# A change to a kernel

A Trainium2 kernel in raw Bass. Each change is traced through the code before it is run; then its result is given, and at the end why.

## The inputs

From the reference program:

~~~python
kernel_name = 'mk_recurrent_d1_jaxref_r2_96d178'
~~~

The reference program's inputs, by name, type and shape:

~~~text
L0_attn_x: float32 [8, 1024, 512]
L0_attn_local_qkv_w: float32 [512, 384]
L0_attn_sparse_qkv_w: float32 [512, 384]
L0_attn_memory_bank: float32 [64, 128]
L0_attn_memory_proj_w: float32 [512, 128]
L0_attn_mem_out_w: float32 [256, 128]
L0_attn_mem_out_b: float32 [128]
L0_attn_pred_in_w: float32 [512, 128]
L0_attn_pred_in_b: float32 [128]
L0_attn_pred1_w: float32 [128, 256]
L0_attn_pred1_b: float32 [256]
L0_attn_pred2_w: float32 [256, 128]
L0_attn_pred2_b: float32 [128]
L0_attn_warboss_w: float32 [512, 512]
L0_attn_warboss_b: float32 [512]
L0_ffn_w1: float32 [512, 2048]
L0_ffn_b1: float32 [2048]
L0_ffn_w2: float32 [2048, 512]
L0_ffn_b2: float32 [512]
~~~

## The kernel

This version passes the check below. Parts that the changes do not touch are left out, as marked.

~~~python
from contextlib import ExitStack
import concourse.bass as bass
from concourse import mybir
F32 = mybir.dt.float32
F32R = mybir.dt.float32r
I32 = mybir.dt.int32
ALU = mybir.AluOpType
ACT = mybir.ActivationFunctionType
AX_X = mybir.AxisListType.X
P = 128
B, S, D = 8, 1024, 512
HD, MEM = 128, 64
WIDTH = 2048
KT = D // P
HALF = 512
TILES = S // P
HTILES = HALF // P
CH = WIDTH // P
TOPK = max(1, int(S * 0.1))
ROUNDS = (TOPK + 7) // 8
ROUNDS_S = (TOPK // 2 + 7) // 8
SCALE = HD ** -0.5
EPS = 1e-5
LOWEST, HIGHEST = -3.0e38, 3.0e38
RSQRT_SEED = float(0x5F3759DF)
NEWTON = 3
LO_ROW = 32
MP, PI, QL, QS, KL, KS, VL, VS = range(8)
JOBS = ["mp", "pi", "ql", "ms", "p1a", "p1b", "qs", "wt", "kl", "ret", "p2", "ks",
        "mo", "tr0", "tr1", "tr2", "tr3", "v01", "v23"]
NJ = len(JOBS)
BANKS = 8
U_KS, U_KL, U_VL, U_VS = 0, 2, 4, 6
T_QL, T_QS, T_MEM, T_PRED = range(4)
def wait_alone(eng, sem, value, passed):
    eng.wait_ge(sem, value)
    eng.sem_inc(passed, 1)
def product(nc, out, w_hi, w_lo, x_hi, x_lo, first, last):
    nc.tensor.matmul(out, w_hi, x_hi, start=first, stop=False)
    nc.tensor.matmul(out, w_hi, x_lo, start=False, stop=False)
    return nc.tensor.matmul(out, w_lo, x_hi, start=False, stop=last)
def build(nc, x, w, out):
    xnT_d = nc.dram_tensor("xnT_scratch", [2 * B, P, KT, HALF], F32)
    kv_d = nc.dram_tensor("kv_scratch", [B, P, 8, HALF], F32)
    tile_d = nc.dram_tensor("tile_scratch", [B * TILES, P, 4, P], F32)
    with ExitStack() as outer:
        def sb(name, shape, dt):
            return outer.enter_context(nc.sbuf_tensor(name, shape, dt))
        ident = sb("ident", [P, P], F32)
        ww_hi = sb("ww_hi", [P, KT, D], F32R)
        ww_lo = sb("ww_lo", [P, KT, D], F32R)
        rows = sb("rows", [P, D], F32R)
        pick = sb("pick", [P, 2, P], F32R)
        w2 = sb("w2", [P, CH, D], F32)
        b1 = sb("b1", [P, CH], F32)
        stage1(nc, x, w, xnT_d, kv_d, tile_d, ident, ww_hi, ww_lo, rows, pick, w2, b1)
        stage2(nc, x, w, xnT_d, kv_d, tile_d, ident, ww_hi, ww_lo, rows, pick, w2, b1, out)
def stage1(nc, x, w, xnT_d, kv_d, tile_d, ident, ww_hi, ww_lo, rows, pick, w2, b1):
    XP, PIN, WT, RET = range(4)
    LO = ["xp", "pin", "wt", "gelu", "ret"]
    KV_SLOT = {"ks": 0, "kl": 1}
    PER = 2 * NJ
    SM_LOADS = 9
    CONSTS = 7
    WK_LOADS = 4
    with ExitStack() as ctx:
        def sb(name, shape, dt):
            return ctx.enter_context(nc.sbuf_tensor(name, shape, dt))
        def sem(name):
            return ctx.enter_context(nc.semaphore(name))
        wp_hi = sb("wp_hi", [P, KT, 8 * P], F32R)
        wp_lo = sb("wp_lo", [P, KT, 8 * P], F32R)
        staged = w2[:, :, :].rearrange("p c n -> p (c n)")
        wp = staged[:, 0:KT * 8 * P].rearrange("p (k n) -> p k n", k=KT)
        ww = staged[:, KT * 8 * P:KT * 8 * P + KT * D].rearrange("p (k n) -> p k n", k=KT)
        sm = sb("sm", [P, 7, P], F32)
        sm_hi = sb("sm_hi", [P, 7, P], F32R)
        sm_lo = sb("sm_lo", [P, 7, P], F32R)
        bkT = sb("bkT", [P, MEM], F32)
        bkT_s = sb("bkT_s", [P, 2, MEM], F32R)
        pick32 = sb("pick32", [P, 2, P], F32)
        rows32 = sb("rows32", [P, D], F32)
        b_pi = sb("b_pi", [P, 1], F32)
        b_p1 = sb("b_p1", [P, 2], F32)
        b_p2 = sb("b_p2", [P, 1], F32)
        b_mo = sb("b_mo", [P, 1], F32)
        xin = sb("xin1", [P, HTILES, D], F32)
        stats = sb("stats", [P, HTILES, 6], F32)
# ... lines 89 to 95 left out
        xnT_lo = sb("xnT1_lo", [P, 2, KT, HALF], F32R)
        act32 = sb("act32", [P, 2, HALF], F32)
        act_hi = sb("act_hi", [P, 4, HALF], F32R)
        act_lo = sb("act_lo", [P, 4, HALF], F32R)
        gelu = sb("gelu", [P, 2, HALF], F32)
        gelu_hi = sb("gelu_hi", [P, 2, HALF], F32R)
        gelu_lo = sb("gelu_lo", [P, 2, HALF], F32R)
        nmx = sb("nmx", [P, HTILES], F32)
        esum = sb("esum", [P, HTILES], F32)
        mscore = sb("mscore", [P, HTILES, MEM], F32)
        einv = sb("einv", [P, HTILES], F32)
        we = sb("we", [P, HTILES, MEM], F32)
        tiles_out = sb("tiles_out", [P, HTILES, 4, P], F32)
        kv_out = sb("kv_out", [P, 4, HALF], F32)
        ps = ctx.enter_context(nc.psum_tensor("ps1", [P, BANKS, 512], F32))
        w_in = [sem(f"w_in{k}") for k in range(KT)]
        ww_in = sem("ww_in")
        sm_in = sem("sm_in")
        rows_in = sem("rows_in")
        w2_in = sem("w2_in")
        consts = sem("consts")
        w_h = sem("w_h")
        w_split = sem("w_split")
        rows_h = sem("rows_h")
        sm_split = sem("sm_split")
        bkT_ps = sem("bkT_ps")
        bkT_out = sem("bkT_out")
        bkT_split = sem("bkT_split")
        x_in = sem("x_in")
        ln_step = sem("ln_step")
        xn_ready = sem("xn_ready")
# ... lines 127 to 139 left out
        def done(n, name):
            return KT + n * NJ + JOBS.index(name) + 1
        def bank(hh, name):
            return (KT + hh * NJ + JOBS.index(name)) % BANKS
        def bank_free(b, hh, name):
            p = hh * NJ + JOBS.index(name)
            own = [q for q in range(-KT, p) if (q - p) % BANKS == 0]
            if isinstance(b, int):
                return KT + own[-1] + 1 if own else None
            near = max(q for q in range(p - BANKS - PER, p) if
                       (q >= 0 and (q - p) % BANKS == 0) or (q < 0 and (q + PER - p) % BANKS == 0))
            return KT + b * PER + near + 1
        def lo(n, name):
            return n * len(LO) + LO.index(name) + 1
        def first(n):
            return isinstance(n, int) and n == 0
        with nc.Block() as block:
            @block.sync
            def _(sp):
                lq, sq = w["local_qkv_w"], w["sparse_qkv_w"]
                sp.dma_start(xin[:, :, :], x[0, 0:HALF, :].rearrange("(t p) d -> p t d", p=P)).then_inc(x_in, 16)
                for k in range(KT):
                    r = slice(k * P, (k + 1) * P)
                    sp.dma_start(wp[:, k, 0:P], w["memory_proj_w"][r, :]).then_inc(w_in[k], 16)
                    sp.dma_start(wp[:, k, P:2 * P], w["pred_in_w"][r, :]).then_inc(w_in[k], 16)
                    pairs = wp[:, k, 2 * P:8 * P].rearrange("p (i h n) -> p i h n", h=2, n=P)
                    for head, weights in enumerate((lq, sq)):
                        sp.dma_start(pairs[:, :, head, :], weights[r, :].rearrange("p (i n) -> p i n", n=P))\
                            .then_inc(w_in[k], 16)
                sp.dma_start(ww[:, :, :], w["warboss_w"].rearrange("(k p) n -> p k n", p=P)).then_inc(ww_in, 16)
                sp.wait_ge(xn_ready, 1)
                sp.dma_start(xin[:, :, :], x[0, HALF:S, :].rearrange("(t p) d -> p t d", p=P)).then_inc(x_in, 16)
                sp.wait_ge(w_split, 2 * KT)
                sp.dma_start(w2[:, :, :], w["w2"].rearrange("(c p) n -> p c n", p=P)).then_inc(w2_in, 16)
                def steps(b):
                    for hh in range(2):
                        n = 2 * b + hh
                        nb = (b + 1) & (B - 1)
                        wait_alone(sp, xn_ready, n + 2, sp_passed)
                        sp.dma_start(xin[:, :, :],
                                     x[bass.ds(nb, 1), hh * HALF:(hh + 1) * HALF, :]
                                     .rearrange("a (t p) d -> p (a t) d", p=P)).then_inc(x_in, 16)
                        sp.wait_ge(bank_read, KT if first(n) else done(n - 1, "tr3"))
                        sp.dma_start(xnT_d[bass.ds(n, 1), :, :, :].rearrange("a p k n -> p (a k) n"),
                                     xnT[:, :, :]).then_inc(xnT_st, 16)
                        def store_kv(first_slot):
                            own = slice(first_slot, first_slot + 2)
                            sp.dma_start(kv_d[bass.ds(b, 1), :, :, :]
                                         .rearrange("a p (u h) n -> p (a u) h n", h=2)[:, own, hh, :],
                                         kv_out[:, own, :]).then_inc(kv_st, 16)
                        wait_alone(sp, bank_read, done(n, "ks"), sp_passed)
                        store_kv(0)
                        sp.wait_ge(bank_read, done(n, "mo"))
                        sp.dma_start(tile_d[bass.ds(n * HTILES, HTILES), :, :, :].rearrange("t p s n -> p t (s n)"),
                                     tiles_out[:, :, :, :].rearrange("p t s n -> p t (s n)")).then_inc(tiles_st, 16)
                        wait_alone(sp, bank_read, done(n, "v23"), sp_passed)
                        store_kv(2)
                steps(0)
                with sp.Fori(1, B) as b:
                    steps(b)
                sp.wait_ge(xnT_st, 16 * 2 * B)
                sp.wait_ge(kv_st, 16 * 4 * B)
                sp.wait_ge(tiles_st, 16 * 2 * B)
                sp.wait_ge(w2_in, 16)
            @block.gpsimd
            def _(pool):
                pool.memset(rows32[:, :], 0.0).then_inc(consts, 1)
                pool.wait_ge(consts, 1)
                pool.memset(sm[MEM:P, 6, :], 0.0).then_inc(consts, 1)
                pool.wait_ge(consts, 2)
                pool.memset(ident[:, :], 0.0).then_inc(consts, 1)
                pool.wait_ge(consts, 3)
                pool.memset(pick32[:, :, :], 0.0).then_inc(consts, 1)
                pool.wait_ge(consts, 4)
                pool.affine_select(out=ident[:, :], in_=ident[:, :], compare_op=ALU.not_equal, fill=1.0,
                                   base=0, pattern=[[-1, P]], channel_multiplier=1).then_inc(consts, 1)
                for i, row in enumerate((0, LO_ROW)):
                    pool.wait_ge(consts, 5 + i)
                    pool.affine_select(out=pick32[:, :, :], in_=pick32[:, :, :], compare_op=ALU.not_equal, fill=1.0,
                                       base=-row, pattern=[[-1, 2], [0, P]], channel_multiplier=1).then_inc(consts, 1)
                for k in range(2 * KT):
                    pool.wait_ge(w_h, k + 1)
                    lo_, src, hi = ((wp_lo[:, k, :], wp[:, k, :], wp_hi[:, k, :]) if k < KT else
                                    (ww_lo[:, k - KT, :], ww[:, k - KT, :], ww_hi[:, k - KT, :]))
                    pool.tensor_tensor(lo_, src, hi.bitcast(F32), ALU.subtract).then_inc(w_split, 1)
            @block.scalar
            def _(act):
                def column(name):
                    return w[name].rearrange("(p a) -> p a", a=1)
                act.dma_start(sm[:, 0:2, :], w["mem_out_w"].rearrange("(k p) n -> p k n", p=P)).then_inc(sm_in, 16)
                act.dma_start(sm[:, 2:4, :], w["pred1_w"].rearrange("p (k n) -> p k n", k=2)).then_inc(sm_in, 16)
                act.dma_start(sm[:, 4:6, :], w["pred2_w"].rearrange("(k p) n -> p k n", p=P)).then_inc(sm_in, 16)
                act.dma_start(sm[0:MEM, 6, :], w["memory_bank"]).then_inc(sm_in, 16)
                act.dma_start(b_pi[:, :], column("pred_in_b")).then_inc(sm_in, 16)
                act.dma_start(b_p2[:, :], column("pred2_b")).then_inc(sm_in, 16)
                act.dma_start(b_mo[:, :], column("mem_out_b")).then_inc(sm_in, 16)
                with nc.allow_non_contiguous_dma(reason="biases by column"):
                    act.dma_start(b_p1[:, :], w["pred1_b"].rearrange("(k p) -> p k", p=P)).then_inc(sm_in, 16)
                    act.dma_start(b1[:, :], w["b1"].rearrange("(k p) -> p k", p=P)).then_inc(sm_in, 16)
                act.wait_ge(consts, 1)
                for row, bias in ((0, "warboss_b"), (1, "b2"), (LO_ROW, "warboss_b"), (LO_ROW + 1, "b2")):
                    act.dma_start(rows32[row:row + 1, :], w[bias].rearrange("(a n) -> a n", a=1)).then_inc(rows_in, 16)
                for k in range(KT):
                    act.wait_ge(w_in[k], 16 * WK_LOADS)
                    nc.scalar.activation(wp_hi[:, k, :], wp[:, k, :], ACT.Copy).then_inc(w_h, 1)
                act.wait_ge(bkT_ps, 1)
                nc.scalar.activation(bkT[:, :], ps[:, BANKS - 1, 0:MEM], ACT.Copy)
                nc.scalar.activation(bkT_s[:, 0, :], ps[:, BANKS - 1, 0:MEM], ACT.Copy).then_inc(bkT_out, 1)
                act.wait_ge(sm_in, 16 * SM_LOADS)
                for k in range(KT):
                    act.wait_ge(job_done, k + 1)
                    nc.scalar.activation(xnT[:, k, :], ps[:, k, :], ACT.Copy)
                    nc.scalar.activation(xnT_hi[:, 0, k, :], ps[:, k, :], ACT.Copy).then_inc(bank_read, 1)
                act.wait_ge(ww_in, 16)
                for k in range(KT):
                    nc.scalar.activation(ww_hi[:, k, :], ww[:, k, :], ACT.Copy).then_inc(w_h, 1)
                def steps(b):
                    for hh in range(2):
                        n = 2 * b + hh
                        for name in JOBS:
                            src = ps[:, bank(hh, name), :]
                            act.wait_ge(job_done, done(n, name))
                            if name == "mp":
                                nc.scalar.activation(act32[:, XP, :], src, ACT.Copy)
                                last = nc.scalar.activation(act_hi[:, XP, :], src, ACT.Copy)
                            elif name == "pi":
                                nc.scalar.activation(act32[:, PIN, :], src, ACT.Identity, bias=b_pi[:, :])
                                last = nc.scalar.activation(act_hi[:, PIN, :], src, ACT.Identity, bias=b_pi[:, :])
                            elif name == "ret":
                                nc.scalar.activation(act32[:, RET % 2, :], src, ACT.Copy)
                                last = nc.scalar.activation(act_hi[:, RET, :], src, ACT.Copy)
                            elif name == "wt":
                                src = ps[0:MEM, bank(hh, name), :]
                                nc.scalar.activation(act32[0:MEM, WT % 2, :], src, ACT.Copy)
                                last = nc.scalar.activation(act_hi[0:MEM, WT, :], src, ACT.Copy)
                            elif name == "ms":
                                act.wait_ge(max_ready, n + 1)
                                for t in range(HTILES):
                                    last = nc.scalar.activation(we[:, t, :], mscore[:, t, :], ACT.Exp,
                                                                bias=nmx[:, t:t + 1], accum_out=esum[:, t:t + 1])
                            elif name in ("p1a", "p1b"):
                                c = int(name == "p1b")
                                last = nc.scalar.activation(gelu[:, c, :], src, ACT.Gelu, bias=b_p1[:, c:c + 1])
                            elif name in ("ql", "qs", "p2", "mo"):
                                if name == "ql" and not first(n):
                                    act.wait_ge(tiles_st, 16 * n)
                                slot = {"ql": T_QL, "qs": T_QS, "p2": T_PRED, "mo": T_MEM}[name]
                                dst = tiles_out[:, :, slot, :]
                                src = src.rearrange("p (t n) -> p t n", n=P)
                                if name in ("p2", "mo"):
                                    bias = b_p2 if name == "p2" else b_mo
                                    last = nc.scalar.activation(dst, src, ACT.Identity, bias=bias[:, :])
                                else:
                                    last = nc.scalar.activation(dst, src, ACT.Copy)
                            elif name in ("kl", "ks"):
                                if name == "kl" and not first(n):
                                    act.wait_ge(kv_st, 32 * n)
                                last = nc.scalar.activation(kv_out[:, KV_SLOT[name], :], src, ACT.Copy)
                            elif name in ("v01", "v23"):
                                c = 2 * P * int(name == "v23")
                                last = nc.scalar.activation(
                                    kv_out[:, 2:4, c:c + 2 * P].rearrange("p h (t n) -> p t h n", n=P),
                                    src.rearrange("p (t h n) -> p t h n", t=2, h=2), ACT.Copy)
                            else:
                                k = int(name[2])
                                if k == 0:
                                    act.wait_ge(xnT_st, 16 * (n + 1))
                                    act.wait_ge(xlo_ready, KT * (n + 1))
                                nc.scalar.activation(xnT[:, k, :], src, ACT.Copy)
                                last = nc.scalar.activation(xnT_hi[:, 1 - hh, k, :], src, ACT.Copy)
                            last.then_inc(bank_read, 1)
                steps(0)
                with act.Fori(1, B) as b:
                    steps(b)
            @block.vector
            def _(dve):
                def subtract(out, value, hi):
                    return nc.vector.tensor_tensor(out, value, hi.bitcast(F32), ALU.subtract)
                def layer_norm(n):
                    if not first(n):
                        nc.vector.sem_clear(ln_step)
                    dve.wait_ge(x_in, 16 * (n + 1))
                    step = [0]
                    def link(ins):
                        ins.then_inc(ln_step, 1)
                        step[0] = step[0] + 1
                        dve.wait_ge(ln_step, step[0])
                    for t in range(HTILES):
                        last = nc.vector.bn_stats(stats[:, t, :], xin[:, t, :])
                    link(last)
                    for t in range(HTILES):
                        last = nc.vector.bn_aggr(mv[:, t, :], stats[:, t, :])
                    link(last)
                    link(nc.vector.tensor_scalar(var[:, :], mv[:, :, 1], EPS, None, ALU.add))
                    link(nc.vector.tensor_scalar(rstd[:, :].bitcast(I32), var[:, :].bitcast(I32),
                                                 -0.5, RSQRT_SEED, ALU.mult, ALU.add))
                    link(nc.vector.tensor_scalar(var[:, :], var[:, :], -0.5, None, ALU.mult))
                    for _ in range(NEWTON):
                        link(nc.vector.tensor_tensor(nt[:, :], rstd[:, :], rstd[:, :], ALU.mult))
                        link(nc.vector.tensor_tensor(nt[:, :], nt[:, :], var[:, :], ALU.mult))
                        link(nc.vector.scalar_tensor_tensor(out=rstd[:, :], in0=nt[:, :], scalar=1.5, in1=rstd[:, :],
                                                            op0=ALU.add, op1=ALU.mult))
                    for t in range(HTILES):
                        last = nc.vector.tensor_scalar(xn[:, t, :], xin[:, t, :], mv[:, t, 0:1],
                                                       rstd[:, t:t + 1], ALU.subtract, ALU.mult)
                    last.then_inc(xn_ready, 1)
                dve.wait_ge(sm_in, 16 * SM_LOADS)
                dve.wait_ge(consts, CONSTS)
                nc.vector.tensor_copy(sm_hi[:, :, :], sm[:, :, :]).then_inc(sm_split, 1)
                dve.wait_ge(sm_split, 1)
                subtract(sm_lo[:, :, :], sm[:, :, :], sm_hi[:, :, :]).then_inc(sm_split, 1)
                layer_norm(0)
                for k in range(KT):
                    dve.wait_ge(bank_read, k + 1)
                    subtract(xnT_lo[:, 0, k, :], xnT[:, k, :], xnT_hi[:, 0, k, :]).then_inc(xlo_ready, 1)
                dve.wait_ge(bkT_out, 1)
                subtract(bkT_s[:, 1, :], bkT[:, :], bkT_s[:, 0, :]).then_inc(bkT_split, 1)
                dve.wait_ge(rows_in, 16 * 4)
                dve.wait_ge(consts, CONSTS)
                nc.vector.tensor_copy(pick[:, :, :], pick32[:, :, :])
                nc.vector.tensor_copy(rows[:, :], rows32[:, :]).then_inc(rows_h, 1)
                dve.wait_ge(rows_h, 1)
                lo_rows = slice(LO_ROW, 2 * LO_ROW)
                subtract(rows[lo_rows, :], rows32[lo_rows, :], rows[lo_rows, :])
                layer_norm(1)
                def steps(b):
                    for hh in range(2):
                        n = 2 * b + hh
                        for name, slot in (("mp", XP), ("pi", PIN)):
                            dve.wait_ge(bank_read, done(n, name))
                            subtract(act_lo[:, slot, :], act32[:, slot, :], act_hi[:, slot, :]).then_inc(lo_ready, 1)
                        dve.wait_ge(job_done, done(n, "ms"))
                        part = ps[:, bank(hh, "ms"), :].rearrange("p (t i m) -> p t i m", i=2, m=MEM)
                        nc.vector.tensor_copy(mscore[:, :, :], part[:, :, 1, :]).then_inc(ms_step, 1)
                        dve.wait_ge(ms_step, 2 * n + 1)
                        nc.vector.tensor_tensor(mscore[:, :, :], mscore[:, :, :], part[:, :, 0, :], ALU.add)\
                            .then_inc(ms_step, 1)
                        dve.wait_ge(ms_step, 2 * n + 2)
                        nc.vector.tensor_reduce(nmx[:, :], mscore[:, :, :], AX_X, ALU.max,
                                                negate=True).then_inc(max_ready, 1)
                        dve.wait_ge(bank_read, done(n, "ms"))
                        nc.vector.reciprocal(einv[:, :], esum[:, :]).then_inc(inv_ready, 1)
                        dve.wait_ge(inv_ready, n + 1)
                        for t in range(HTILES):
                            last = nc.vector.tensor_scalar(we[:, t, :], we[:, t, :], einv[:, t:t + 1], None, ALU.mult)
                        last.then_inc(wn_ready, 1)
                        dve.wait_ge(bank_read, done(n, "p1b"))
                        nc.vector.tensor_copy(gelu_hi[:, :, :], gelu[:, :, :]).then_inc(ghi_ready, 1)
                        dve.wait_ge(bank_read, done(n, "wt"))
                        subtract(act_lo[0:MEM, WT, :], act32[0:MEM, WT % 2, :], act_hi[0:MEM, WT, :]).then_inc(lo_ready, 1)
                        dve.wait_ge(ghi_ready, n + 1)
                        subtract(gelu_lo[:, :, :], gelu[:, :, :], gelu_hi[:, :, :]).then_inc(lo_ready, 1)
                        dve.wait_ge(bank_read, done(n, "ret"))
                        subtract(act_lo[:, RET, :], act32[:, RET % 2, :], act_hi[:, RET, :]).then_inc(lo_ready, 1)
                        for k in range(KT):
                            dve.wait_ge(bank_read, done(n, f"tr{k}"))
                            subtract(xnT_lo[:, 1 - hh, k, :], xnT[:, k, :], xnT_hi[:, 1 - hh, k, :])\
                                .then_inc(xlo_ready, 1)
                        layer_norm(n + 2)
                steps(0)
                with dve.Fori(1, B) as b:
                    steps(b)
            @block.tensor
            def _(pe):
                pe.wait_ge(sm_in, 16 * SM_LOADS)
                pe.wait_ge(consts, CONSTS)
                nc.tensor.transpose(ps[:, BANKS - 1, 0:MEM], sm[0:MEM, 6, :], ident[0:MEM, 0:MEM]).then_inc(bkT_ps, 1)
                def transposes(k, bk):
                    for t in range(HTILES):
                        last = nc.tensor.transpose(ps[:, bk, t * P:(t + 1) * P], xn[:, t, k * P:(k + 1) * P],
                                                   ident[:, :])
                    return last
                pe.wait_ge(xn_ready, 1)
                for k in range(KT):
                    transposes(k, k).then_inc(job_done, 1)
                pe.wait_ge(w_split, KT)
                pe.wait_ge(sm_split, 2)
                pe.wait_ge(bkT_split, 1)
                def steps(b):
                    for hh in range(2):
                        n = 2 * b + hh
                        pe.wait_ge(xlo_ready, KT * (n + 1))
                        for name in JOBS:
                            bk = bank(hh, name)
                            dst = ps[:, bk, :]
                            free = bank_free(b, hh, name)
                            if free is not None:
                                pe.wait_ge(bank_read, free)
                            columns = {"mp": MP, "pi": PI, "ql": QL, "qs": QS, "kl": KL, "ks": KS}
                            if name in columns:
                                c = slice(columns[name] * P, (columns[name] + 1) * P)
                                for k in range(KT):
                                    last = product(nc, dst, wp_hi[:, k, c], wp_lo[:, k, c], xnT_hi[:, hh, k, :],
                                                   xnT_lo[:, hh, k, :], k == 0, k == KT - 1)
                            elif name == "ms":
                                pe.wait_ge(lo_ready, lo(n, "xp"))
                                for t in range(HTILES):
                                    c = slice(t * P, (t + 1) * P)
                                    nc.tensor.matmul(dst[:, 2 * t * MEM:2 * (t + 1) * MEM], act_hi[:, XP, c],
                                                     bkT_s[:, :, :], start=True, stop=False)
                                    last = nc.tensor.matmul(dst[:, 2 * t * MEM:(2 * t + 1) * MEM], act_lo[:, XP, c],
                                                            bkT_s[:, 0, :], start=False, stop=True)
                            elif name in ("p1a", "p1b"):
                                c = 2 + int(name == "p1b")
                                pe.wait_ge(lo_ready, lo(n, "pin"))
                                last = product(nc, dst, sm_hi[:, c, :], sm_lo[:, c, :], act_hi[:, PIN, :],
                                               act_lo[:, PIN, :], True, True)
                            elif name == "wt":
                                wait_alone(pe, wn_ready, n + 1, pe_passed)
                                for t in range(HTILES):
                                    last = nc.tensor.transpose(ps[0:MEM, bk, t * P:(t + 1) * P], we[:, t, :],
                                                               ident[:, :])
                            elif name == "ret":
                                pe.wait_ge(lo_ready, lo(n, "wt"))
                                last = product(nc, dst, sm_hi[0:MEM, 6, :], sm_lo[0:MEM, 6, :],
                                               act_hi[0:MEM, WT, :], act_lo[0:MEM, WT, :], True, True)
                            elif name == "p2":
                                pe.wait_ge(lo_ready, lo(n, "gelu"))
                                for c in range(2):
                                    last = product(nc, dst, sm_hi[:, 4 + c, :], sm_lo[:, 4 + c, :],
                                                   gelu_hi[:, c, :], gelu_lo[:, c, :], c == 0, c == 1)
                            elif name == "mo":
                                pe.wait_ge(lo_ready, lo(n, "ret"))
                                for c, slot in enumerate((XP, RET)):
                                    last = product(nc, dst, sm_hi[:, c, :], sm_lo[:, c, :], act_hi[:, slot, :],
                                                   act_lo[:, slot, :], c == 0, c == 1)
                            elif name in ("v01", "v23"):
                                v = slice(VL * P, (VS + 1) * P)
                                for tt in range(2):
                                    t = 2 * int(name == "v23") + tt
                                    c = slice(t * P, (t + 1) * P)
                                    for k in range(KT):
                                        last = product(nc, dst[:, tt * 2 * P:(tt + 1) * 2 * P], xnT_hi[:, hh, k, c],
                                                       xnT_lo[:, hh, k, c], wp_hi[:, k, v], wp_lo[:, k, v],
                                                       k == 0, k == KT - 1)
                            else:
                                if name == "tr0":
                                    pe.wait_ge(xn_ready, n + 2)
                                last = transposes(int(name[2]), bk)
                            last.then_inc(job_done, 1)
                steps(0)
                with pe.Fori(1, B) as b:
                    steps(b)
def stage2(nc, x, w, xnT_d, kv_d, tile_d, ident, ww_hi, ww_lo, rows, pick, w2, b1, out):
    HC = CH // HTILES
    BC = 2 * CH
    GAP = 4
    with ExitStack() as ctx:
        def sb(name, shape, dt):
            return ctx.enter_context(nc.sbuf_tensor(name, shape, dt))
        def sem(name):
            return ctx.enter_context(nc.semaphore(name))
# ... lines 492 to 528 left out
        scores = ctx.enter_context(nc.psum_tensor("scores", [P, S], F32))
        hid = ctx.enter_context(nc.psum_tensor("hid", [P, HALF], F32))
        o = ctx.enter_context(nc.psum_tensor("o", [P, D], F32))
        acc = ctx.enter_context(nc.psum_tensor("acc", [P, HTILES, D], F32))
# ... lines 533 to 571 left out
        R_GATES, R_MAX, R_INVERSE = 2, 5, 6
        STEPS = 2 + (2 * ROUNDS - 1) + (2 * ROUNDS_S - 1) + 2
        def known_first(v, least):
            return isinstance(v, int) and v < least
        with nc.Block() as block:
            @block.sync
            def _(sp):
                def load_w1(C, c):
                    if not known_first(C, 2):
                        sp.wait_ge(w1_l, C - 1)
                    sp.dma_start(w1[:, c % 2, :, :], w["w1"].rearrange("(k p) n -> p k n", p=P)
                                 [:, :, (c % CH) * P:(c % CH + 1) * P]).then_inc(w1_in[c % 2], 16)
                def load_kv(b, u, src):
                    before = 8 * b + u - 3
                    if not known_first(before, 1):
                        wait_alone(sp, xn_l, before, sp_passed)
                    sp.dma_start(units[:, u % 4, :], kv_d[bass.ds(src, 1), :, u, :]
                                 .rearrange("a p n -> p (a n)")).then_inc(units_in[u % 4], 16)
                def load_xn(h, k, src):
                    wait_alone(sp, kv_l, 4 * h + k + 1, sp_passed)
                    sp.dma_start(units[:, k, :], xnT_d[bass.ds(src, 1), :, k, :]
                                 .rearrange("a p n -> p (a n)")).then_inc(units_in[k], 16)
                def load_tl(m, src):
                    if not known_first(m, 1):
                        wait_alone(sp, tl_l, m, sp_passed)
                    sp.dma_start(tl[:, :, :], tile_d[bass.ds(src, 1), :, :, :]
                                 .rearrange("a p s n -> p (a s) n")).then_inc(tl_in, 16)
# ... lines 599 to 611 left out
                def load_x(m, b, T):
                    if not known_first(m, 2):
                        wait_alone(sp, fin_ready, m - 1, sp_passed)
                    sp.dma_start(xin[:, T % 2, :], x[bass.ds(b, 1), T * P:(T + 1) * P, :]
                                 .rearrange("a p n -> p (a n)")).then_inc(xr_in[T % 2], 16)
                def store(m, b, T):
                    wait_alone(sp, fin_ready, m + 1, sp_passed)
                    sp.dma_start(out[bass.ds(b, 1), T * P:(T + 1) * P, :].rearrange("a p n -> p (a n)"),
                                 gate[:, T % HTILES, :]).then_inc(out_st[T % HTILES], 16)
# ... lines 621 to 648 left out
                slots(0)
                with sp.Fori(1, B) as b:
                    slots(b)
                for T in range(HTILES, TILES):
# ... lines 653 to 661 left out
            def _(act):
                def hi(out_, src, ready):
                    return nc.scalar.activation(out_, src, ACT.Copy).then_inc(ready, 1)
                def split_w1(C, c):
                    act.wait_ge(w1_in[c % 2], 8 * (C - c % 2) + 16)
                    hi(w1_hi[:, c % 2, :, :], w1[:, c % 2, :, :], w1_h)
                def split_kv(g, u):
                    act.wait_ge(units_in[u % 4], 8 * (g - u % 4) + 16)
                    hi(kv_hi[:, u, :], units[:, u % 4, :], kv_h)
                def split_xn(h, k):
                    act.wait_ge(units_in[k], 32 * h + 32)
                    hi(xnT_hi[:, k, :], units[:, k, :], xn_h)
                def split_tl(m, parity):
                    act.wait_ge(tl_in, 16 * m + 16)
                    hi(tl_hi[:, parity, :, :], tl[:, :, :], tl_h)
                def sparse_scores(m, parity):
                    act.wait_ge(ss_done, m + 1)
                    if not known_first(m, 2):
                        act.wait_ge(masked, m - 1)
                    nc.scalar.activation(sc[:, parity, :], scores[:, :], ACT.Copy, scale=SCALE).then_inc(sc_ready, 1)
                def chunk(C, c, h_next):
                    act.wait_ge(f1_done, C + 1)
                    if not known_first(C, 2):
                        act.wait_ge(h_l, C - 1)
                        act.wait_ge(f2_done, C - 1)
                    bias = b1[:, c % CH:c % CH + 1]
                    nc.scalar.activation(h32[:, c % 2, :], hid[:, :], ACT.Relu, bias=bias)
                    nc.scalar.activation(h_hi[:, c % 2, :], hid[:, :], ACT.Relu, bias=bias).then_inc(h_h, 1)
                    hi(w2_hi[:, c % 2, :], w2[:, c % CH, :], w2_h)
                    if c % CH == CH - 1:
# ... lines 692 to 694 left out
                def transposed(i):
                    act.wait_ge(tr_done, i + 1)
                    for j in range(2):
                        if not known_first(i, 1):
                            act.wait_ge(pT_l, 2 * i - 1 + j)
                        c = slice(j * 512, (j + 1) * 512)
                        nc.scalar.activation(pT[:, j, :], scores[:, c], ACT.Copy)
                        nc.scalar.activation(pT_s[:, j * HTILES:(j + 1) * HTILES, 0, :],
                                             scores[:, c].rearrange("p (t n) -> p t n", n=P), ACT.Copy)\
                            .then_inc(pT_h, 1)
                def head_out(i, head):
                    act.wait_ge(pv_done, i + 1)
                    nc.scalar.activation(at[:, head, :, :], o[:, 0:2 * P].rearrange("p (i n) -> p i n", n=P), ACT.Copy)
                    nc.scalar.activation(at_hi[:, head, :], o[:, 0:P], ACT.Copy).then_inc(at_h, 1)
                def gates(h):
                    for t in range(HTILES):
                        act.wait_ge(ffn_done, HTILES * h + t + 1)
                        if not known_first(h, 1):
                            act.wait_ge(out_st[t], 16 * h)
                        nc.scalar.activation(gate[:, t, :], acc[:, t, :], ACT.Tanh, scale=0.5).then_inc(tanh_ready, 1)
                def mix(m, t):
                    act.wait_ge(mix_done, m + 1)
                    if not known_first(m, HTILES):
                        act.wait_ge(prod_ready, m - HTILES + 1)
                    nc.scalar.activation(mixed[:, t, :], o[:, :], ACT.Copy, scale=0.5).then_inc(mix_ready, 1)
                split_tl(0, 0)
                split_kv(0, U_KS)
# ... lines 722 to 728 left out
                def sparse_probabilities(m):
                    act.wait_ge(invs_ready, m + 1)
                    nc.scalar.activation(prob[:, 1, :], prob[:, 1, :], ACT.Copy, scale=inv[:, 1:2]).then_inc(pr_ready, 1)
                def slots(b):
                    for T in range(TILES):
# ... lines 734 to 786 left out
            def _(pool):
                def lo(out_, value, hi_, ready):
                    return nc.gpsimd.tensor_tensor(out_, value, hi_.bitcast(F32), ALU.subtract).then_inc(ready, 1)
                def split_w1(C, c):
                    pool.wait_ge(w1_h, C + 1)
                    lo(w1_lo[:, c % 2, :, :], w1[:, c % 2, :, :], w1_hi[:, c % 2, :, :], w1_l)
                def split_kv(g, u):
                    pool.wait_ge(kv_h, g + 1)
                    lo(kv_lo[:, u, :], units[:, u % 4, :], kv_hi[:, u, :], kv_l)
                def split_tl(m, parity):
                    pool.wait_ge(tl_h, m + 1)
                    lo(tl_lo[:, parity, :, :], tl[:, :, :], tl_hi[:, parity, :, :], tl_l)
                def chunk(C, c):
                    pool.wait_ge(h_h, C + 1)
                    lo(h_lo[:, c % 2, :], h32[:, c % 2, :], h_hi[:, c % 2, :], h_l)
                    pool.wait_ge(w2_h, C + 1)
                    lo(w2_lo[:, c % 2, :], w2[:, c % CH, :], w2_hi[:, c % 2, :], w2_l)
                    split_w1(C + 2, c + 2)
                def transposed(i):
                    for j in range(2):
                        pool.wait_ge(pT_h, 2 * i + j + 1)
                        half = slice(j * HTILES, (j + 1) * HTILES)
                        lo(pT_s[:, half, 1, :], pT[:, j, :].rearrange("p (t n) -> p t n", n=P), pT_s[:, half, 0, :], pT_l)
                def head_out(i, head):
                    pool.wait_ge(at_h, i + 1)
                    lo(at[:, head, 0, :], at[:, head, 0, :], at_hi[:, head, :], at_left)
                    pool.wait_ge(at_left, i + 1)
                    nc.gpsimd.tensor_tensor(at_lo[:, head, :], at[:, head, 0, :], at[:, head, 1, :], ALU.add)\
                        .then_inc(at_l, 1)
                def residual(m, T):
                    t = T % HTILES
                    pool.wait_ge(gate_ready, m + 1)
                    pool.wait_ge(mix_ready, m + 1)
                    nc.gpsimd.tensor_tensor(gate[:, t, :], gate[:, t, :], mixed[:, t, :], ALU.mult)\
                        .then_inc(prod_ready, 1)
                    pool.wait_ge(prod_ready, m + 1)
                    pool.wait_ge(xr_in[T % 2], 8 * (m - T % 2) + 16)
                    nc.gpsimd.tensor_tensor(gate[:, t, :], gate[:, t, :], xin[:, T % 2, :], ALU.add)\
                        .then_inc(fin_ready, 1)
# ... lines 826 to 872 left out
                def apply_threshold(m, T):
                    dve.wait_ge(step, 1 + STEPS * (T + 1))
                    dve.wait_ge(es_ready, m + 1)
                    nc.vector.scalar_tensor_tensor(out=prob[:, 1, :], in0=sc[:, T % 2, :], scalar=kth[:, :],
                                                   in1=prob[:, 1, :], op0=ALU.is_ge, op1=ALU.mult,
                                                   accum_out=sums[:, 1:2]).then_inc(masked, 1)
                    dve.wait_ge(masked, m + 1)
                    nc.vector.reciprocal(inv[:, 1:2], sums[:, 1:2]).then_inc(invs_ready, 1)
                def gates(h):
                    for t in range(HTILES):
                        dve.wait_ge(tanh_ready, HTILES * h + t + 1)
                        nc.vector.scalar_tensor_tensor(out=gate[:, t, :], in0=gate[:, t, :], scalar=1.0,
                                                       in1=acc[:, t, :], op0=ALU.add, op1=ALU.mult)\
                            .then_inc(gate_ready, 1)
                def full_max(m):
                    dve.wait_ge(sl_done, m + 1)
                    nc.vector.tensor_reduce(mxl[:, :], scores[:, :], AX_X, ALU.max).then_inc(nml_step, 1)
                    dve.wait_ge(nml_step, m + 1)
                    nc.vector.tensor_scalar(nml[:, :], mxl[:, :], -SCALE, None, ALU.mult).then_inc(nml_ready, 1)
                def full_inverse(m):
                    dve.wait_ge(el_ready, m + 1)
                    nc.vector.reciprocal(inv[:, 0:1], sums[:, 0:1]).then_inc(invl_ready, 1)
                def search(m, T, b):
                    done = [1 + STEPS * T]
                    def count(ins):
                        ins.then_inc(step, 1)
                        done[0] += 1
                        return done[0]
# ... lines 901 to 935 left out
                def gates_of_half(m, T, b):
                    if T % HTILES == 0 and not known_first(m, 1):
                        gates(2 * b + T // HTILES - 1)
                def split_xn(h):
                    for k in range(KT):
                        dve.wait_ge(xn_h, KT * h + k + 1)
                        nc.vector.tensor_tensor(xnT_lo[:, k, :], units[:, k, :], xnT_hi[:, k, :].bitcast(F32),
                                                ALU.subtract).then_inc(xn_l, 1)
# ... lines 944 to 963 left out
            def _(pe):
                def f1(C, c, h):
                    pe.wait_ge(w1_l, C + 1)
                    if not known_first(C, 1):
                        pe.wait_ge(h_h, C)
                    for k in range(KT):
                        if c % CH == 0:
                            pe.wait_ge(xn_l, KT * h + k + 1)
                        last = product(nc, hid[:, :], w1_hi[:, c % 2, k, :], w1_lo[:, c % 2, k, :],
                                       xnT_hi[:, k, :], xnT_lo[:, k, :], k == 0, k == KT - 1)
                    last.then_inc(f1_done, 1)
# ... lines 975 to 989 left out
                def head_scores(parity, slot, unit, done):
                    for j in range(2):
                        last = product(nc, scores[:, j * 512:(j + 1) * 512], tl_hi[:, parity, slot, :],
                                       tl_lo[:, parity, slot, :], kv_hi[:, unit + j, :], kv_lo[:, unit + j, :],
                                       True, True)
                    last.then_inc(done, 1)
                def transposes(i, head):
                    pe.wait_ge(pr_ready, i + 1)
                    for j in range(TILES):
                        last = nc.tensor.transpose(scores[:, j * P:(j + 1) * P], prob[:, head, j * P:(j + 1) * P],
                                                   ident[:, :])
                    last.then_inc(tr_done, 1)
# ... lines 1002 to 1012 left out
                def sparse_head_out(m, b_kv):
                    pe.wait_ge(at_h, 2 * m + 1)
                    pe.wait_ge(kv_l, b_kv)
                    head_out(2 * m + 1, U_VS)
                def mix(m, parity):
                    pe.wait_ge(at_l, 2 * m + 2)
                    for j in range(2):
                        product(nc, o[:, :], at_hi[:, j, :], at_lo[:, j, :], ww_hi[:, j, :], ww_lo[:, j, :],
                                j == 0, False)
                    for j in (T_MEM, T_PRED):
                        product(nc, o[:, :], tl_hi[:, parity, j, :], tl_lo[:, parity, j, :], ww_hi[:, j, :],
                                ww_lo[:, j, :], False, False)
                    nc.tensor.matmul(o[:, :], pick[:, 0, :], rows[:, :], start=False, stop=True)\
                        .then_inc(mix_done, 1)
                def sparse_scores(m, parity, kv_count):
                    pe.wait_ge(tl_l, m + 1)
                    if kv_count is not None:
                        pe.wait_ge(kv_l, kv_count)
                    head_scores(parity, T_QS, U_KS, ss_done)
# ... lines 1032 to 1076 left out
def program(nc, ins, out):
    names = {n.removeprefix("L0_attn_").removeprefix("L0_ffn_"): a for n, a in ins.items()}
    build(nc, names["x"], names, out)
_OUT = ((B, S, D), "float32")
_ORDER = ["L0_attn_x", "L0_attn_local_qkv_w", "L0_attn_sparse_qkv_w", "L0_attn_memory_bank",
# ... lines 1082 to 1084 left out
def kernel(**inputs):
# ... lines 1086 to 1091 left out
    for name in _ORDER:
        a = _np.ascontiguousarray(inputs[name])
        arrays[f"in_{name}"] = a
        args[name] = nc.dram_tensor(f"in_{name}", a.shape, _mybir.dt.from_np(a.dtype), kind="ExternalInput").ap()
    shape, dtype = _OUT
    out = nc.dram_tensor("out_0", shape, _mybir.dt.from_np(_np.dtype(dtype)), kind="ExternalOutput").ap()
# ... lines 1098 to 1101 left out
~~~

## The check

Each version is built for the chip and then run in the instruction-level simulator with its race detector on. The run must end, and the outputs must be finite and agree with the reference within bounds. A version can fail by a data race, a semaphore race, a deadlock, NaN or inf, wrong values, a read of memory that it has not written, or a refusal by the build. The simulator fills memory that was never written with NaN and refuses most reads of bytes that still belong to an earlier tile. The race detector takes semaphore waits and drains, with what follows from them, as order. Queue order serves between TensorE's matmuls and transposes, except in the row-tile case below; on another engine it does not order a compute instruction's write after an earlier compute instruction's read, whatever the distance. It also counts as data races, when nothing orders them, two engines on one PSUM bank and 32-partition quadrant, reads included; two matmuls from different row tiles of one tiling mode into one bank and quadrant; and two Pool instructions in which different Q7 cores both read or both write the same 16 partitions, the cores being counted from each operand's start partition. A wait on an engine's compute instruction covers its earlier compute instructions. Most reads of SBUF or PSUM bytes last written under another tensor's name are refused, padding included.

## Change 1, to the kernel above

~~~diff
--- before.py
+++ after.py
@@ -26,8 +26,8 @@
 NEWTON = 3
 LO_ROW = 32
 MP, PI, QL, QS, KL, KS, VL, VS = range(8)
-JOBS = ["mp", "pi", "ql", "ms", "p1a", "p1b", "qs", "wt", "kl", "ret", "p2", "ks",
-        "mo", "tr0", "tr1", "tr2", "tr3", "v01", "v23"]
+JOBS = ["mp", "pi", "ql", "ms", "p1a", "p1b", "qs", "wt", "kl", "ks", "ret", "p2",
+        "tr0", "tr1", "tr2", "tr3", "mo", "v01", "v23"]
 NJ = len(JOBS)
 BANKS = 8
 U_KS, U_KL, U_VL, U_VS = 0, 2, 4, 6
@@ -62,7 +62,6 @@
     PER = 2 * NJ
     SM_LOADS = 9
     CONSTS = 7
-    WK_LOADS = 4
     with ExitStack() as ctx:
         def sb(name, shape, dt):
             return ctx.enter_context(nc.sbuf_tensor(name, shape, dt))
@@ -108,6 +107,7 @@
         tiles_out = sb("tiles_out", [P, HTILES, 4, P], F32)
         kv_out = sb("kv_out", [P, 4, HALF], F32)
         ps = ctx.enter_context(nc.psum_tensor("ps1", [P, BANKS, 512], F32))
+        mp_in = sem("mp_in")
         w_in = [sem(f"w_in{k}") for k in range(KT)]
         ww_in = sem("ww_in")
         sm_in = sem("sm_in")
@@ -156,15 +156,15 @@
         with nc.Block() as block:
             @block.sync
             def _(sp):
-                lq, sq = w["local_qkv_w"], w["sparse_qkv_w"]
                 sp.dma_start(xin[:, :, :], x[0, 0:HALF, :].rearrange("(t p) d -> p t d", p=P)).then_inc(x_in, 16)
+                for m, name in ((MP, "memory_proj_w"), (PI, "pred_in_w")):
+                    sp.dma_start(wp[:, :, m * P:(m + 1) * P], w[name].rearrange("(k p) n -> p k n", p=P))\
+                        .then_inc(mp_in, 16)
                 for k in range(KT):
-                    r = slice(k * P, (k + 1) * P)
-                    sp.dma_start(wp[:, k, 0:P], w["memory_proj_w"][r, :]).then_inc(w_in[k], 16)
-                    sp.dma_start(wp[:, k, P:2 * P], w["pred_in_w"][r, :]).then_inc(w_in[k], 16)
                     pairs = wp[:, k, 2 * P:8 * P].rearrange("p (i h n) -> p i h n", h=2, n=P)
-                    for head, weights in enumerate((lq, sq)):
-                        sp.dma_start(pairs[:, :, head, :], weights[r, :].rearrange("p (i n) -> p i n", n=P))\
+                    for head, weights in enumerate((w["local_qkv_w"], w["sparse_qkv_w"])):
+                        sp.dma_start(pairs[:, :, head, :],
+                                     weights[k * P:(k + 1) * P, :].rearrange("p (i n) -> p i n", n=P))\
                             .then_inc(w_in[k], 16)
                 sp.dma_start(ww[:, :, :], w["warboss_w"].rearrange("(k p) n -> p k n", p=P)).then_inc(ww_in, 16)
                 sp.wait_ge(xn_ready, 1)
@@ -239,17 +239,18 @@
                 act.wait_ge(consts, 1)
                 for row, bias in ((0, "warboss_b"), (1, "b2"), (LO_ROW, "warboss_b"), (LO_ROW + 1, "b2")):
                     act.dma_start(rows32[row:row + 1, :], w[bias].rearrange("(a n) -> a n", a=1)).then_inc(rows_in, 16)
+                act.wait_ge(mp_in, 32)
                 for k in range(KT):
-                    act.wait_ge(w_in[k], 16 * WK_LOADS)
+                    act.wait_ge(w_in[k], 32)
                     nc.scalar.activation(wp_hi[:, k, :], wp[:, k, :], ACT.Copy).then_inc(w_h, 1)
-                act.wait_ge(bkT_ps, 1)
-                nc.scalar.activation(bkT[:, :], ps[:, BANKS - 1, 0:MEM], ACT.Copy)
-                nc.scalar.activation(bkT_s[:, 0, :], ps[:, BANKS - 1, 0:MEM], ACT.Copy).then_inc(bkT_out, 1)
                 act.wait_ge(sm_in, 16 * SM_LOADS)
                 for k in range(KT):
                     act.wait_ge(job_done, k + 1)
                     nc.scalar.activation(xnT[:, k, :], ps[:, k, :], ACT.Copy)
                     nc.scalar.activation(xnT_hi[:, 0, k, :], ps[:, k, :], ACT.Copy).then_inc(bank_read, 1)
+                act.wait_ge(bkT_ps, 1)
+                nc.scalar.activation(bkT[:, :], ps[:, BANKS - 1, 0:MEM], ACT.Copy)
+                nc.scalar.activation(bkT_s[:, 0, :], ps[:, BANKS - 1, 0:MEM], ACT.Copy).then_inc(bkT_out, 1)
                 act.wait_ge(ww_in, 16)
                 for k in range(KT):
                     nc.scalar.activation(ww_hi[:, k, :], ww[:, k, :], ACT.Copy).then_inc(w_h, 1)
@@ -343,12 +344,12 @@
                         last = nc.vector.tensor_scalar(xn[:, t, :], xin[:, t, :], mv[:, t, 0:1],
                                                        rstd[:, t:t + 1], ALU.subtract, ALU.mult)
                     last.then_inc(xn_ready, 1)
+                layer_norm(0)
                 dve.wait_ge(sm_in, 16 * SM_LOADS)
                 dve.wait_ge(consts, CONSTS)
                 nc.vector.tensor_copy(sm_hi[:, :, :], sm[:, :, :]).then_inc(sm_split, 1)
                 dve.wait_ge(sm_split, 1)
                 subtract(sm_lo[:, :, :], sm[:, :, :], sm_hi[:, :, :]).then_inc(sm_split, 1)
-                layer_norm(0)
                 for k in range(KT):
                     dve.wait_ge(bank_read, k + 1)
                     subtract(xnT_lo[:, 0, k, :], xnT[:, k, :], xnT_hi[:, 0, k, :]).then_inc(xlo_ready, 1)
@@ -401,9 +402,6 @@
                     steps(b)
             @block.tensor
             def _(pe):
-                pe.wait_ge(sm_in, 16 * SM_LOADS)
-                pe.wait_ge(consts, CONSTS)
-                nc.tensor.transpose(ps[:, BANKS - 1, 0:MEM], sm[0:MEM, 6, :], ident[0:MEM, 0:MEM]).then_inc(bkT_ps, 1)
                 def transposes(k, bk):
                     for t in range(HTILES):
                         last = nc.tensor.transpose(ps[:, bk, t * P:(t + 1) * P], xn[:, t, k * P:(k + 1) * P],
@@ -412,6 +410,9 @@
                 pe.wait_ge(xn_ready, 1)
                 for k in range(KT):
                     transposes(k, k).then_inc(job_done, 1)
+                pe.wait_ge(sm_in, 16 * SM_LOADS)
+                pe.wait_ge(consts, CONSTS)
+                nc.tensor.transpose(ps[:, BANKS - 1, 0:MEM], sm[0:MEM, 6, :], ident[0:MEM, 0:MEM]).then_inc(bkT_ps, 1)
                 pe.wait_ge(w_split, KT)
                 pe.wait_ge(sm_split, 2)
                 pe.wait_ge(bkT_split, 1)
~~~

### Trace

1. Hunks in order.
 - H1: JOBS is reordered: `ks` moves ahead of `ret` and `p2`, and `mo` moves behind `tr3`. This touches `done`, `bank`, `bank_free` and the ps1 banks.
 - H2, H3: `WK_LOADS` goes and the semaphore `mp_in` comes.
 - H4: two whole-matrix loads fill wp columns 0:128 and 128:256 on `mp_in`. `w_in[k]` now receives two increments of 16.
 - H5: ACT waits `mp_in` 32 and `w_in[k]` 32. The bkT evacuation moves behind the four xnT evacuations.
 - H6: `layer_norm(0)` moves ahead of DVE's `sm_in` and `consts` waits and the sm split.
 - H7, H8: PE's `sm_in` and `consts` waits and the bank transpose move behind the four first transposes. Touched: ident, xn, ps banks 0 to 3 and 7, job_done, bkT_ps.

2. Loads of wp. Each w_in[k] gets one load per head, 16 each, so 32 is the full count. mp_in gets 2 x 16 = 32, also full. The destination `wp[:, :, m * P:(m + 1) * P]` is [128, 4, 128], and the source rearranged `(k p) n -> p k n` from [512, 128] has the same shape. MP=0 and PI=1 give columns 0:128 and 128:256, the same columns as before, and the pairs view fills 256:1024. ACT reads wp[:, k, :] after both waits. Pool's subtract reads wp after `pool.wait_ge(w_h, k + 1)`, which follows ACT's waits. Every byte is written before its first read. The last read of wp and ww still precedes the w2 load through `sp.wait_ge(w_split, 2 * KT)`.

3. Job order and banks. The indices now run mp0 pi1 ql2 ms3 p1a4 p1b5 qs6 wt7 kl8 ks9 ret10 p2 11 tr0 12 to tr3 15, mo16 v01 17 v23 18. For n=0, bank = (4 + index) % 8: mp 4, pi 5, ql 6, ms 7, p1a 0, p1b 1, qs 2, wt 3, kl 4, ks 5, ret 6, p2 7, tr0 0, mo 4. Does ms find bank 7 free of the bkT transpose? `own` has no member (-5 is outside the range), so there is no bank wait. However, PE first passes `pe.wait_ge(bkT_split, 1)`, which DVE raises after bkT_out, raised by ACT's last read of bank 7. p1a waits for 4-4+1 = 1 and ret (q=2) waits for 4+2+1 = 7. In the loop, `near` handles p=0 for even n: candidates below 0 with (q+38) % 8 == 0 give q=-6, the earlier half's position 13 of 19 at bank (4+19+13) % 8 = 4. The bank matches that of mp.

4. Does the reordering make a cycle? SP's steps run: xn_ready n+2, tr3 of n-1, xnT store, ks, mo, v23. ACT's tr0 of n waits `xnT_st` 16(n+1), whose store needs tr3 of n-1 and an xn_ready that does not depend on tr0 of n: for n=0 it comes from layer_norm(1), later from layer_norm(n+1) at the end of half n-1. SP then waits for ks (index 9, before tr0), and mo and v23 come later. The tile store waits for mo, and by then ql, qs and p2 have been evacuated, since bank_read comes from ACT in order. kl waits kv_st 32n, posted by the earlier half's two stores. No cycle appears.

5. The lo order on DVE stays xp, pin, wt, gelu, ret. ret's subtract waits for bank_read of ret (index 10), then DVE waits for tr0 to tr3. PE's p2 needs gelu: DVE reaches it after p1b and wt, both early. mo needs ret's count, and PE reaches mo after tr3. DVE raises it before waiting for tr0. act32 slot 1 is written by pi and then ret. The pi subtract is finished, because ACT at ms waits max_ready, which DVE raises after it. act32 slot 0 is likewise covered for wt.

6. xnT_hi and xnT_lo halves: tr writes side 1-hh while v01, v23 and now mo read side hh or other buffers. The previous readers of side 1-hh, v23 of n-1, precede tr0 on PE and ACT waits job_done of tr0. That closes with the job wait.

7. bkT on ACT: PE raises job_done 1 to 4, then bkT_ps. ACT takes them in that order. DVE waits bank_read 1 to 4 and then bkT_out, also in that order. PE waits sm_in and consts in between, and those depend only on ACT's own DMAs and Pool. Before its `sm_in` wait ACT waits only on consts 1, mp_in and w_in. Startup does not hang.

8. H6: `layer_norm(0)` needs `dve.wait_ge(x_in, 16)` and its own ln_step chain. It reads xin, stats and similar, nothing built by Pool. The sm split keeps both its waits. Nothing fails here by itself, but xn_ready 1 no longer follows `dve.wait_ge(consts, CONSTS)`.

9. H7, H8: the removed block held `pe.wait_ge(consts, CONSTS)` ahead of every PE instruction. The new PE start is `pe.wait_ge(xn_ready, 1)`, followed by `transposes(k, k)`, each of whose 4 transposes takes `ident[:, :]` as an operand. Who writes ident? Pool: `pool.memset(ident[:, :], 0.0)` (consts 3) and `pool.affine_select(out=ident[:, :], ...)` (consts 5). Does xn_ready 1 carry consts 5 in any way? xn_ready 1 comes from DVE's last tensor_scalar of layer_norm(0). DVE's only outside wait before that is x_in 16, posted by SP's first DMA, which SP issues with no wait. ACT's `act.wait_ge(consts, 1)` reaches neither DVE nor SP at that point, and would cover only the rows32 memset. Pool's consts 3 and 5 have no path to PE's first 16 transposes. The `pe.wait_ge(consts, CONSTS)` now stands after them, too late to order the earlier reads.

10. Could an unseen line supply the order? Lines 89 to 95 and 127 to 139 sit among buffer and semaphore declarations, and the PE, DVE, SP and Pool startup code is printed in full. The Trainium skill's architecture overview says that engines run in parallel and synchronise only through semaphores, so the likely earlier finish of Pool's short chain is timing, not order. In time, the x load of 1 MiB plus the norm chain probably outlasts seven small Pool instructions, so the values would likely be right. The race detector counts waits, not time.

11. Neighbours: the bank 7 transpose reads ident and sm after both waits, so it is ordered. Its K=64 transpose goes into bank 7 while the first transposes use banks 0 to 3, so no row-tile clash arises. ACT reads banks 0 to 3 after each job_done, on banks that PE is no longer writing.

12. Weighing: job order, wp loads and bkT all hold. One fault stands: Pool's writes of ident (memset and affine_select) and TensorE's reads of it in the first sixteen transposes are unordered on every schedule, since no semaphore chain joins them. A read of an unwritten ident would need Pool to be very late, which is unlikely. The forecast is a data race report on ident in SBUF.

Verdict before the run: it fails with a data race (chance of passing: 3 in 100).

### Result

The version failed with a data race.

~~~text
RaceCondition: Single-core race (core 0)
READ(ident) without proper synchronization with prior op WRITE(ident) which is Pool instruction #10, but this READ is only synchronized with Pool instructions through #4.
Prior Instruction I-221 :  PL TensorScalarAffineSelect out=[dt.float32@ident_set:[[128, 128], [1, 128]]] in=[R[Pool_val_1065353216_222], dt.float32@ident_set:[[128, 128], [1, 128]]] base=0 pattern=[[-1, 128]] channel_multiplier=1 compare_op=AluOpType.not_equal fill_value=nan  update:S[consts]++1
Current Instruction I-1089 :  PE Matmult wait:S[xn_ready]>=1 out=[dt.float32@ps1_set:[[4096, 128], [1, 128]]] in=[dt.float32@ident_set:[[128, 128], [1, 128]], dt.float32@xn_set:[[2048, 128], [1, 128]]] start_tensor_calc=True stop_tensor_calc=True is_transpose=True tile_size=(128, 128) tile_position=(0, 0) 
~~~

## Trying a fix

Step 9 already found this fault. The message's WRITE(ident), I-221, is Pool's `affine_select`, the fifth increment of `consts`; its READ, I-1089, is a first-round transpose on PE that waits only for `xn_ready` 1. A `consts` wait must precede those transposes on PE.

~~~diff
--- before.py
+++ after.py
@@ -408,4 +408,5 @@
                                                    ident[:, :])
                     return last
+                pe.wait_ge(consts, CONSTS)
                 pe.wait_ge(xn_ready, 1)
                 for k in range(KT):
~~~

PE now passes all seven Pool increments before any of the sixteen transposes reads `ident`, so both the memset and the select are ordered. Pool's constants wait for no other engine, so no cycle arises, and the full count leaves no uncounted increment. The later wait becomes redundant but harmless. The `sm_in` wait stays behind the transposes, as the change intended. The remaining risk is a fault in the new job order or bank order that the early stop hid; recounting found none. Chance of passing: 93 in 100.

The patched version passed the check.

The run confirms that a `consts` wait ahead of the first transposes removes the report and that the rest of change 1 passes with it; the patched version was not run on a chip. The patch cures the fault. It asks for 7 where `ident` needs 5, so PE also waits for the two selects on `pick32`, and the transposes can no longer overlap Pool's constants. The later `consts` wait stays, redundant. A `consts` wait on DVE ahead of `layer_norm(0)` would order the read too, through `xn_ready`; that version was not run.

## Why change 1 failed

The rule comes from the Trainium skill's architecture overview: engines run in parallel and only semaphores order them. In the starting kernel two waits protected the read of `ident`: PE's own `pe.wait_ge(consts, CONSTS)`, and DVE's `dve.wait_ge(consts, CONSTS)` ahead of `layer_norm(0)`, which `xn_ready` carried to PE. A chip has the same unordered read. Whether it would actually return a half-built identity was not run; Pool's short chain likely ends before the x load and the norm.

The trace in hindsight. The forecast was right, and by the real cause. Step 9 decided it by asking who writes `ident` and following `xn_ready` 1 back to its origin; step 8 had already noted the DVE side of the lost order. Step 10 rests its view of likely values on a timing guess, which no run shows. The patched version keeps the new job order, the `mp_in` loads and the later bkT evacuation, so its pass supports steps 2 to 7, for the check only.

To carry over. When a start-up wait is moved later on one engine, list every operand of the instructions that now run ahead of it, constants such as an identity included. Then follow the remaining semaphores to see whether any still carries the writer of each, above all when another engine's waits were reordered in the same change.
